# A change to a kernel

A Trainium2 kernel in Tile. Each change is traced through the code before it is run; then its result is given, and at the end why.

## The inputs

From the reference program:

~~~python
kernel_name = 'mk_conv_seq_d2_conv_nhwc256_1bb9ec'
~~~

The reference program's inputs, by name, type and shape:

~~~text
x: float32 [4, 64, 64, 256]
L0_conv_Wq: float32 [256, 32]
L0_conv_bq: float32 [32]
L0_conv_Wk: float32 [256, 32]
L0_conv_bk: float32 [32]
L0_conv_Wv: float32 [256, 256]
L0_conv_bv: float32 [256]
L0_conv_gamma: float32 []
L1_conv_w_perc: float32 [768, 1, 3, 3]
L1_conv_b_perc: float32 [768]
L1_conv_w_up1: float32 [512, 768, 1, 1]
L1_conv_b_up1: float32 [512]
L1_conv_w_up2: float32 [256, 512, 1, 1]
L1_conv_b_up2: float32 [256]
L1_conv_w_qkv: float32 [768, 256]
L1_conv_b_qkv: float32 [768]
~~~

## The kernel

This version passes the check below. Parts that the changes do not touch are left out, as marked.

~~~python
from contextlib import ExitStack
from itertools import chain
import concourse.bass as bass
import concourse.tile as tile
from concourse import mybir
from concourse.masks import make_identity
from concourse._compat import with_exitstack
F32 = mybir.dt.float32
AF = mybir.ActivationFunctionType
ALU = mybir.AluOpType
AX = mybir.AxisListType
PSUM = bass.MemoryType.PSUM
P = 128
B, H, W, C = 4, 64, 64, 256
N = H * W
CQK = C // 8
CH = C // P
HP, WP = H + 2, W + 2
NB = 512
RB = NB // W
NBLK = N // NB
NT = N // P
TPB = NB // P
TAPS = 9
KR, KW = 4, W // 2
HALO = KR // 2
QR, QW = KR + 2, KW + 1
UP = KR // 2 + 1
MULT = 3
NPC = MULT * CH
HID = 2 * C
NHC = HID // P
NEG = -1.0e30
GRP = P // CQK
NG = NT // GRP
NSLOT = B * NBLK
WATCH_MAX = 1.0e22
LAG_PERC, LAG_HID, LAG_ATT = 2, 3, 5
# ... lines 39 to 58 left out
):
    nc = tc.nc
    const = ctx.enter_context(tc.tile_pool(name="const", bufs=1))
    def loaded(src, name, shape=None, queue=None):
        t = const.tile(list(shape or src.shape), F32, tag=name, name=name)
        (queue or nc.sync).dma_start(out=t, in_=src)
        return t
    ones = const.tile([P, P], F32, tag="ones", name="ones")
    watched = const.tile([P, NB], F32, tag="watched", name="watched")
    bad = const.tile([P, 1], mybir.dt.int32, tag="bad", name="bad")
    def unshifted():
        fctx = ExitStack()
        pool = fctx.enter_context(tc.tile_pool(name="fast", bufs=1))
        psum = fctx.enter_context(tc.tile_pool(name="fastp", bufs=1, space=PSUM))
        def tile_of(shape, tag, name, bufs=1):
            return pool.tile(shape, F32, tag=tag, name=name, bufs=bufs)
        def bank(tag, name):
            return psum.tile([P, NB], F32, tag=tag, name=name, bufs=2)
        turns = ["m"]
        def job_bank(name):
            turns.append(turns.pop(0))
            return bank("m", name) if turns[-1] == "m" else turns[-1]
        xp = pool.tile([P, CH, HP * WP], F32, tag="xp", name="xp")
        xv = xp.rearrange("p c (h w) -> p c h w", w=WP)
        def renew(slot, cs=slice(0, CH)):
            b, g = divmod(slot, NBLK)
            at = slice((1 + g * RB) * WP, (1 + (g + 1) * RB) * WP)
            nc.sync.dma_start(out=xp[:, cs, at], in_=x[b, :, cs, at])
        wqk = pool.tile([P, CH, 2, CQK], F32, tag="wqk", name="wqk")
        nc.scalar.dma_start(out=wqk, in_=w_qk)
# ... lines 89 to 94 left out
        bqk2 = pool.tile([P, 1], F32, tag="bqk2", name="bqk2")
# ... lines 96 to 100 left out
        renew(3)
        nc.gpsimd.memset(ones, 1.0)
        nc.gpsimd.memset(watched, 0.0)
        for c in range(CH):
            nc.gpsimd.memset(xp[:, c, 0:WP], 0.0)
            nc.gpsimd.memset(xp[:, c, (HP - 1) * WP :], 0.0)
        near = pool.tile([P, 2, QR, QW], F32, tag="near", name="near")
# ... lines 108 to 120 left out
        ident = pool.tile([P, P], F32, tag="ident", name="ident")
        make_identity(nc, ident)
        def watch(values):
            nc.gpsimd.tensor_tensor(watched, watched, values, ALU.add)
        queries, keys, values, staged = {}, {}, {}, {}
# ... lines 126 to 152 left out
        def project_qk(s):
# ... lines 154 to 161 left out
            st = tile_of([P, NB], "st", f"st_{s}")
# ... lines 163 to 169 left out
            for r in range(2):
# ... lines 171 to 178 left out
                if s + r:
                    nc.sync.dma_start(
                        out=packed[:, bass.ts(s + r, NB)], in_=st[at : at + CQK, :]
                    )
        def project_v(s, pair, tag="m"):
            xc = staged[s]
            if pair == 0:
                values[s] = tile_of([P, TPB, C], "v", f"v_{s}", NBLK + 1)
            ps = bank(tag, f"v_{s}_{pair}")
            for i in range(2):
                for kin in range(CH):
                    nc.tensor.matmul(
                        ps[:, i * C : (i + 1) * C],
                        lhsT=xc[:, kin, bass.ts(2 * pair + i, P)], rhs=wv[:, kin, :],
                        start=(kin == 0), stop=(kin == CH - 1),
                    )
            nc.vector.tensor_tensor(
                values[s][:, 2 * pair : 2 * pair + 2, :],
                ps.rearrange("p (t c) -> p t c", c=C),
                bv.unsqueeze(1).to_broadcast([P, 2, C]),
                ALU.add,
            )
        def projections(s):
            pair = [lambda: project_qk(s)] if s % 2 == 0 else []
            return pair + [lambda: project_v(s, 0), lambda: project_v(s, 1)]
        def spread_queries(s):
            queries[s] = tile_of([P, NB], "qa", f"qa_{s}", 2)
            for j in range(GRP):
                nc.sync.dma_start(
                    out=queries[s][j * CQK : (j + 1) * CQK, :],
                    in_=packed[:, bass.ts(s, NB)],
                )
        energies, weights, sums, accs = {}, {}, {}, {}
        def energy(s, G):
            e = psum.tile([P, GRP, NB], F32, tag="e", name=f"e_{s}_{G}", bufs=1)
            key = keys[s - s % NBLK + G]
            for j in range(GRP):
                rows = slice(j * CQK, (j + 1) * CQK)
                nc.tensor.matmul(
                    e[:, j, :], lhsT=key[rows, :], rhs=queries[s][rows, :],
                    start=True, stop=True,
                )
            energies[s, G] = e
        def weight(s, G, half):
            p = tile_of([P, 2, NB], "p", f"p_{s}_{G}_{half}", 3)
            nc.scalar.activation(p, energies[s, G][:, 2 * half : 2 * half + 2, :], AF.Exp)
            weights[s, G, half] = p
        def product(s, G, half):
            p = weights[s, G, half]
            first = G == 0 and half == 0
            if first:
                accs[s] = [bank("acc", f"acc_{s}_{c}") for c in range(CH)]
            v = values[s - s % NBLK + G]
            for i in range(2):
# ... lines 233 to 238 left out
        def add_up(s, G, half):
            p = weights[s, G, half]
            if G == 0 and half == 0:
                sums[s] = tile_of([P, 2, NB], "den", f"den_{s}")
                nc.vector.tensor_copy(sums[s], p)
                return
            den = sums[s]
            nc.vector.tensor_tensor(den, den, p, ALU.add)
            if G == NG - 1 and half == 1:
                nc.vector.tensor_tensor(den[:, 0, :], den[:, 0, :], den[:, 1, :], ALU.add)
        def finish(s, parts=((0, RB),)):
            g = s % NBLK
            den, acc = sums.pop(s), accs.pop(s)
            dps = bank("m", f"dps_{s}")
            nc.tensor.matmul(dps, lhsT=ones, rhs=den[:, 0, :], start=True, stop=True)
            rden = tile_of([P, NB], "rden", f"rden_{s}", 2)
            os = [tile_of([P, NB], "o", f"o_{s}_{c}", 3) for c in range(CH)]
            for r0, r1 in parts:
                n = slice(r0 * W, r1 * W)
                nc.vector.reciprocal(rden[:, n], dps[:, n])
                for c, o in enumerate(os):
                    nc.vector.scalar_tensor_tensor(
                        o[:, n], acc[c][:, n], gam[:, 0:1], rden[:, n], ALU.mult, ALU.mult
                    )
                for c, o in enumerate(os):
                    dst = xv[:, c, 1 + g * RB + r0 : 1 + g * RB + r1, 1 : 1 + W]
                    nc.vector.tensor_tensor(
                        dst, o[:, n].rearrange("p (h w) -> p h w", w=W), dst, ALU.add
                    )
                if r1 == RB:
                    watch(den[:, 0, :])
                    watch(rden)
                    for o in os:
                        watch(o)
                yield
        percs, hids, hs = {}, {}, {}
        NPERC = NPC + 3
        def spare(name):
            return tile_of([P, TPB, C], "v", name, NBLK + 1).rearrange(
                "p (a t) c -> p a (t c)", a=2
            )
        def perceive(s, parts):
            g = s % NBLK
            ahead = s >= NSLOT - LAG_PERC
            percs.setdefault(s, {})
            def begin(i):
                if not ahead:
                    perc = tile_of([P, NB], "perc", f"perc_{s}_{i}", NPERC)
                else:
                    if i % 2 == 0:
                        percs[s, i] = spare(f"perc_{s}_{i}")
                    perc = percs[s, i - i % 2][:, i % 2, :]
                percs[s][i] = perc
                tap_of(i, 0, 0, RB)
            def tap_of(i, tap, r0, r1):
                half, j = divmod(i, MULT)
                dy, dx = divmod(tap, 3)
                acc = percs[s][i].rearrange("p (h w) -> p h w", w=W)[:, r0:r1, :]
                win = xv[:, half, g * RB + dy + r0 : g * RB + dy + r1, dx : dx + W]
                wt = wperc[:, half, j, tap : tap + 1]
                if tap == 0:
                    nc.scalar.activation(
                        acc, win, AF.Identity, bias=bperc[:, half, j : j + 1], scale=wt
                    )
                else:
                    nc.vector.scalar_tensor_tensor(acc, win, wt, acc, ALU.mult, ALU.add)
            for i, taps, r0, r1 in parts:
                if taps[0] == 0:
                    if i not in percs[s]:
                        begin(i)
                    if ahead and i + 1 < NPC:
                        begin(i + 1)
                for tap in taps:
                    if tap > 0:
                        tap_of(i, tap, r0, r1)
                        yield
        whole = [(i, range(TAPS), 0, RB) for i in range(NPC)]
        LOW = TAPS - 3
# ... lines 317 to 320 left out
        lower = [(i, range(LOW, TAPS), RB - 1, RB) for i in range(NPC)]
        def hidden(s, d):
            if d == 0:
                hids[s] = tile_of([P, NHC, NB], "hid", f"hid_{s}")
            ps = job_bank(f"hid_{s}_{d}")
            for i in range(NPC):
                nc.tensor.matmul(
                    ps, lhsT=wup1[:, i, bass.ts(d, P)], rhs=percs[s][i],
                    start=(i == 0), stop=(i == NPC - 1),
                )
            nc.scalar.activation(hids[s][:, d, :], ps, AF.Gelu, bias=bup1[:, d : d + 1])
        def below(s):
            hs[s] = tile_of([P, CH, 2, HALO + RB, KW], "h", f"h_{s}", 3)
            if s == 0:
                nc.vector.memset(hs[s][:, :, :, :HALO, :], 0.0)
            else:
                nc.scalar.copy(hs[s][:, :, :, :HALO, :], hs[s - 1][:, :, :, RB:, :])
            if s == NSLOT:
                nc.vector.memset(hs[s][:, :, :, HALO : 2 * HALO, :], 0.0)
        def pixels(s, c):
            return hs[s][:, c, :, HALO:, :].rearrange("p a h w -> p h a w")
        def update(s, c):
            g = s % NBLK
            if c == 0:
                below(s)
            ps = job_bank(f"dx_{s}_{c}")
            for d in range(NHC):
                nc.tensor.matmul(
# ... lines 349 to 351 left out
            for half in range(2):
                cols = slice(half * KW, (half + 1) * KW)
                nc.vector.scalar_tensor_tensor(
# ... lines 355 to 357 left out
                    xv[:, c, 1 + g * RB : 1 + (g + 1) * RB, 1 + cols.start : 1 + cols.stop],
                    ALU.add, ALU.add,
                )
        guides, lvs, near_ws, lsums, lrdens, pads, spares, results = [], {}, {}, {}, {}, {}, {}, {}
        wg = pool.tile([P, CH, C], F32, tag="wg", name="wg")
        small = pool.tile([P, 2 * CH + 1], F32, tag="small", name="small")
        bg, wc, bc = small[:, :CH], small[:, CH : 2 * CH], small[0:1, 2 * CH :]
        def combine_steps():
            names, ws, turned = ("wq", "wk"), [], []
            for i, name in enumerate(names):
                w = tile_of([P, CH, C], "perc", f"{name}_in", NPERC)
                nc.sync.dma_start(out=w, in_=w_qkv[:, :, i * C : (i + 1) * C])
                ws.append(w)
            yield
            for name, w in zip(names, ws):
                t = tile_of([P, CH, C], "perc", f"{name}_turned", NPERC)
                ps = job_bank(f"{name}_turning")
                for d in range(CH):
                    for kin in range(CH):
# ... lines 377 to 380 left out
                nc.vector.tensor_copy(t, ps.rearrange("p (d c) -> p d c", c=C))
                turned.append(t)
                yield
            wq, wk = turned
            ps = job_bank("wg")
# ... lines 386 to 410 left out
            nc.vector.tensor_copy(small[:, : 2 * CH], ps[:, : 2 * CH])
            nc.vector.tensor_scalar(bc, ps[0:1, 4:5], -(C**-0.5), None, ALU.mult)
            yield
        def guide(s, i):
            if s == 0 and i == 0:
                guides.append(tile_of([P, CH, UP + RB, W], "lq", "lq"))
                nc.vector.memset(guides[0][:, :, :UP, :], 0.0)
            elif i == 0:
                nc.scalar.copy(guides[0][:, :, :UP, :], guides[0][:, :, RB:, :])
            ps = job_bank(f"g_{s}_{i}")
            for kin in range(CH):
                nc.tensor.matmul(
# ... lines 423 to 425 left out
            nc.scalar.activation(
                guides[0][:, i, UP:, :].rearrange("p h w -> p (h w)"), ps, AF.Identity,
                bias=bg[:, i : i + 1],
            )
        def border(s):
            g = s % NBLK
            ps = job_bank(f"c_{s}")
            row = {0: 0, NBLK - 1: RB - 1}.get(g)
            n_side = 2 * RB
            parts = [
                (slice(half * RB, (half + 1) * RB), lambda h, half=half: h[:, :, half, half * (KW - 1)])
                for half in range(2)
            ]
            if row is not None:
                parts.append((slice(n_side, n_side + W), lambda h: h[:, row]))
            for to, of in parts:
                for kin in range(CH):
                    nc.tensor.matmul(
                        ps[0:1, to], lhsT=wc[:, kin : kin + 1], rhs=of(pixels(s, kin)),
                        start=(kin == 0), stop=(kin == CH - 1),
                    )
            n = parts[-1][0].stop
            if s < NSLOT - 1:
                pad = tile_of([1, 2 * RB + W], "pad", f"pad_{s}")
            else:
                pads["last"] = tile_of([P, NB], "st", f"pad_{s}")
                nc.gpsimd.memset(pads["last"], 0.0)
                pad = pads["last"][0:1, : 2 * RB + W]
            nc.scalar.activation(pad[:, :n], ps[0:1, :n], AF.Exp, bias=bc, scale=-(C**-0.5))
            nc.gpsimd.tensor_scalar(pad[:, :n], pad[:, :n], 3.0, None, ALU.mult)
            pads[s] = pad
            if s == NSLOT - 1:
                ends = both(pad)[1][:, 0 : W : W - 1]
                nc.gpsimd.tensor_scalar(ends, ends, 2.0 / 3.0, None, ALU.mult)
        def keys_of(s, t, half, kin):
            return hs[s][:, kin, half, t * KR : (t + 1) * KR, :].rearrange("p h w -> p (h w)")
        def local_values(s, t):
            ps = job_bank(f"lv_{s}_{t}")
            for half in range(2):
                for kin in range(CH):
# ... lines 466 to 468 left out
                        start=(kin == 0), stop=(kin == CH - 1),
                    )
            for half in range(2):
                if s < NSLOT:
                    lvs[s, t, half] = tile_of([P, C], "lv", f"lv_{s}_{t}_{half}", 8)
                else:
                    if not half:
                        pair = spare(f"lv_{s}")
                    lvs[s, t, half] = pair[:, half, :C]
                lv = lvs[s, t, half]
                nc.vector.tensor_tensor(lv, ps[:, half * C : (half + 1) * C], blv, ALU.add)
                if s >= NSLOT - 1:
                    square = tile_of([P, 2, NB], "den", f"lv_{s}_{t}_{half}_2")[:, 0, :C]
                    nc.gpsimd.tensor_tensor(square, lv, lv, ALU.mult)
                    nc.gpsimd.tensor_tensor(watched[:, :C], watched[:, :C], square, ALU.add)
        def pieces(s):
            return (
                ((s, 0), slice(0, 3), slice(3, 6)),
                ((s, 1), slice(1, 7), slice(0, 6)),
                ((s + 1, 0), slice(5, 8), slice(0, 3)),
            )
        def columns(half):
            return slice(half * (KW - 1), half * (KW - 1) + QW)
        def scores(s, half):
            g = s % NBLK
            ps = job_bank(f"s_{s}_{half}")
            tiles, rows, top = (2, QR, 0) if s < NSLOT else (1, UP, RB)
            n = tiles * rows * QW
            for t in range(tiles):
                for kin in range(CH):
                    nc.tensor.matmul(
                        ps[:, t * QR * QW : t * QR * QW + rows * QW].rearrange(
                            "p (h w) -> p h w", w=QW
                        ),
                        lhsT=keys_of(s, t, half, kin),
                        rhs=guides[0][:, kin, top + t * KR : top + t * KR + rows, columns(half)],
                        start=(kin == 0), stop=(kin == CH - 1),
                    )
            if s < NSLOT - 1:
                p = tile_of([P, 2 * QR * QW], f"lp{half}", f"lp_{s}_{half}", 2)
            else:
                if not half:
                    spares[s] = spare(f"lp_{s}")
                p = spares[s][:, half, : 2 * QR * QW]
            near_ws[s, half] = p.rearrange("p (t h w) -> p t h w", t=2, w=QW)
            nc.scalar.activation(p[:, :n], ps[:, :n], AF.Exp, scale=C**-0.5)
            engine = nc.vector if s >= NSLOT - 2 else nc.gpsimd
            pv = p[:, :n].rearrange("p (t n) -> p t n", t=tiles)
            mask = near[:, half, :rows, :].rearrange("p h w -> p (h w)")
            engine.tensor_tensor(
                pv, pv, mask.unsqueeze(1).to_broadcast([P, tiles, rows * QW]), ALU.mult
            )
            if g == 0:
                nc.gpsimd.memset(p[P // 2 :, : UP * QW], 0.0)
                if s < NSLOT:
                    nc.gpsimd.memset(p[: P // 2, UP * QW : QR * QW], 0.0)
            if s >= NSLOT - 1:
                nc.gpsimd.tensor_tensor(watched[:, :n], watched[:, :n], p[:, :n], ALU.add)
        def both(pad):
            side, line = pad[:, : 2 * RB], pad[:, 2 * RB : 2 * RB + W]
            return side.rearrange("p (w h) -> p h w", w=2), line
        def local_sum(s):
            g = s % NBLK
            t = tile_of([P, NB], "lsum", f"lsum_{s}")
            tv = t.rearrange("p (h w) -> p h w", w=W)
            engine = nc.vector if s >= NSLOT - 2 else nc.gpsimd
            engine.memset(t, 0.0)
            for half in range(2):
                for (block, t_), rows, of in pieces(s):
                    to = tv[:, rows, columns(half)]
                    engine.tensor_tensor(to, to, near_ws[block, half][:, t_, of, :], ALU.add)
            one = t[0:1, :].rearrange("p (h w) -> p h w", w=W)
            side, line = both(pads.pop(s))
            edge = one[:, :, 0 : W : W - 1]
            nc.gpsimd.tensor_tensor(edge, edge, side, ALU.add)
            for at, row in ((0, 0), (NBLK - 1, RB - 1)):
                if g == at:
                    ends = line[:, 0 : W : W - 1]
                    nc.gpsimd.tensor_scalar(ends, ends, 2.0 / 3.0, None, ALU.mult)
                    nc.gpsimd.tensor_tensor(one[:, row, :], one[:, row, :], line, ALU.add)
            watch(t)
            lsums[s] = t
        def local_denominator(s):
            ps = job_bank(f"ld_{s}")
            if s < NSLOT - 1:
                nc.tensor.matmul(ps, lhsT=ones, rhs=lsums.pop(s), start=True, stop=True)
            else:
                pv = ps.rearrange("p (h w) -> p h w", w=W)
                side, line = both(pads["last"])
                todo = [
                    (pv[:, rows, columns(half)], near_ws[block, half][:, t, of, :])
                    for half in range(2) for (block, t), rows, of in pieces(s)
                ]
                todo += [(pv[:, :, 0 : W : W - 1], side), (pv[:, RB - 1, :], line)]
                for i, (to, p) in enumerate(todo):
                    nc.tensor.matmul(
                        to, lhsT=ones, rhs=p, start=(i == 0), stop=(i == len(todo) - 1),
                        skip_group_check=True,
                    )
            lrdens[s] = tile_of([P, NB], "rden", f"lrden_{s}", 2)
            nc.vector.reciprocal(lrdens[s], ps)
            watch(lrdens[s])
        def local_product(s, c):
            b, g = divmod(s, NBLK)
            ps = job_bank(f"lo_{s}_{c}")
            pv = ps.rearrange("p (h w) -> p h w", w=W)
            todo = [(half, *piece) for half in range(2) for piece in pieces(s)]
            for i, (half, (block, t), rows, of) in enumerate(todo):
                nc.tensor.matmul(
                    pv[:, rows, columns(half)],
                    lhsT=lvs[block, t, half][:, bass.ts(c, P)],
                    rhs=near_ws[block, half][:, t, of, :],
                    start=(i == 0), stop=(i == len(todo) - 1), skip_group_check=True,
                )
            o = tile_of([P, NB], "o", f"lo_{s}_{c}", 3)
            nc.vector.tensor_tensor(o, ps, lrdens[s], ALU.mult)
            if s < NSLOT - 1:
                watch(o)
            engine, res = nc.gpsimd, o
            if s >= NSLOT - 2:
                if c == 0:
                    results[s] = tile_of([P, CH, NB], "xc", f"res_{s}", 2)
                engine, res = nc.vector, results[s][:, c, :]
            ov, rv = (t.rearrange("p (h a w) -> p h a w", a=2, w=KW) for t in (o, res))
            engine.tensor_tensor(rv, ov, pixels(s, c), ALU.add)
            nc.sync.dma_start(out=out[b, :, c, bass.ts(g, NB)], in_=res)
        def job(f, s, *args, n=NSLOT):
            return [lambda: f(s, *args)] if 0 <= s < n else []
        fetch(0)
        fetch(1)
        project_v(0, 0, "acc")
        project_qk(0)
        project_v(0, 1, "acc")
        for i in range(4, NBLK):
            renew(i)
# ... lines 604 to 614 left out
        wlv = pool.tile([P, CH, C], F32, tag="wlv", name="wlv")
        combine = combine_steps()
        def early(s):
            fetch(s)
            fetch(s + 1)
            project_qk(s)
# ... lines 621 to 623 left out
        for slot in range(NSLOT):
# ... lines 625 to 664 left out
            for point in range(points):
# ... lines 666 to 684 left out
                while stepped < min(n_steps, -(-(point + 1) * n_steps // (points - 2))):
                    next(conv, None)
                    stepped += 1
                if slot == 0 and point == NG:
                    next(combine)
                    blqk = loaded(b_lqk, "blqk")
                    wperc = loaded(w_perc, "wperc")
# ... lines 692 to 703 left out
            for _ in conv:
                pass
            if slot < NSLOT - 1:
                next(finish(slot))
        spread = psum.tile([P, GRP, NB], F32, tag="e", name="spread", bufs=1)
        turns[:] = [spread[:, 0], spread[:, 1], "m", spread[:, 2], spread[:, 3], "m"]
        last = NSLOT - 1
        conv = perceive(last, whole)
        def run(*jobs):
            for f, s, *args, steps in jobs:
                f(s, *args)
                for _ in range(steps):
                    next(conv, None)
        finishing = finish(last, ((0, 1), (1, RB)))
        next(finishing)
        run((guide, last - 2, 0, 0), (guide, last - 2, 1, 0))
        for _ in perceive(last - 1, lower):
            pass
        next(finishing)
        run(
            (scores, last - 2, 0, 1), (scores, last - 2, 1, 1), (local_sum, last - 3, 0),
            (hidden, last - 1, 0, 6), (hidden, last - 1, 1, 6), (local_denominator, last - 3, 0),
            (hidden, last - 1, 2, 6), (local_product, last - 3, 0, 1), (hidden, last - 1, 3, 6),
            (local_product, last - 3, 1, 1), (border, last - 2, 0), (update, last - 1, 0, 4),
            (update, last - 1, 1, 4), (local_values, last - 1, 0, 2), (guide, last - 1, 0, 2),
            (local_values, last - 1, 1, 2), (guide, last - 1, 1, 2), (scores, last - 1, 0, 2),
            (scores, last - 1, 1, 2), (local_sum, last - 2, 0),
        )
        for _ in conv:
            pass
        run(
            (hidden, last, 0, 0), (hidden, last, 1, 0), (local_denominator, last - 2, 0),
            (hidden, last, 2, 0), (local_product, last - 2, 0, 0), (hidden, last, 3, 0),
            (local_product, last - 2, 1, 0), (border, last - 1, 0), (update, last, 0, 0),
            (update, last, 1, 0), (below, NSLOT, 0), (local_values, last, 0, 0),
            (guide, last, 0, 0), (local_values, last, 1, 0), (guide, last, 1, 0),
            (local_values, NSLOT, 0, 0), (border, last, 0),
            (scores, last, 0, 0), (scores, last, 1, 0), (local_sum, last - 1, 0),
            (scores, NSLOT, 0, 0), (scores, NSLOT, 1, 0), (local_denominator, last - 1, 0),
            (local_product, last - 1, 0, 0), (local_product, last - 1, 1, 0),
            (local_denominator, last, 0), (local_product, last, 0, 0), (local_product, last, 1, 0),
        )
        good = tile_of([P, 3], "good", "good")
        nc.vector.tensor_reduce(good[:, 0:1], watched, axis=AX.X, op=ALU.add)
        nc.vector.tensor_scalar(good[:, 1:2], good[:, 0:1], -WATCH_MAX, None, ALU.is_ge)
        nc.vector.scalar_tensor_tensor(
            good[:, 2:3], good[:, 0:1], WATCH_MAX, good[:, 1:2], ALU.is_le, ALU.mult
        )
        ps = bank("m", "good_sum")
        nc.tensor.matmul(ps[:, :1], lhsT=ones, rhs=good[:, 2:3], start=True, stop=True)
        nc.vector.tensor_scalar(bad, ps[:, :1], P - 0.5, None, ALU.is_lt)
        fctx.close()
        return wv, bv, gam, wperc, bperc, wup1, bup1, wup2, bup2, blqk, blv
    def shifted():
        sctx = ExitStack()
        own = sctx.enter_context(tc.tile_pool(name="own", bufs=1))
        xpool = sctx.enter_context(tc.tile_pool(name="x", bufs=2))
        ps_acc = sctx.enter_context(tc.tile_pool(name="ps_acc", bufs=4, space=PSUM))
        ps_e = sctx.enter_context(tc.tile_pool(name="ps_e", bufs=2, space=PSUM))
        ps_m = sctx.enter_context(tc.tile_pool(name="ps_m", bufs=2, space=PSUM))
        def bank(pool, tag, name):
            return pool.tile([P, NB], F32, tag=tag, name=name)
        def load_x(b):
            t = xpool.tile([P, CH, HP * WP], F32, tag="xp", name=f"xps_{b}")
            nc.sync.dma_start(out=t, in_=x[b])
            return t
        wqk = own.tile([P, CH, 2, CQK], F32, tag="wqk", name="wqk")
        nc.scalar.dma_start(out=wqk, in_=w_qk)
        wqkv = own.tile([P, CH, 3 * C], F32, tag="wqkv", name="wqkv")
        nc.scalar.dma_start(out=wqkv, in_=w_qkv)
        bqk = own.tile([CQK, 2], F32, tag="bqk", name="bqk")
        nc.scalar.dma_start(out=bqk, in_=b_qk)
        ident = own.tile([P, P], F32, tag="ident", name="ident")
        make_identity(nc, ident)
        zrow = own.tile([P, WP], F32, tag="zrow", name="zrow")
        nc.gpsimd.memset(zrow, 0.0)
        mask = own.tile([P, 4, WP], F32, tag="mask", name="mask")
        nc.gpsimd.memset(mask, 0.0)
        for half in range(2):
# ... lines 783 to 792 left out
        def layer0_shifted(b, xp, pool, ppool):
            xv = xp.rearrange("p c (h w) -> p c h w", w=WP)
            def tokens(kin, row, rows):
                return xv[:, kin, 1 + row : 1 + row + rows, 1 : 1 + W]
            qa = pool.tile([CQK + 1, N], F32, tag="qa", name=f"qas_{b}")
            ka = pool.tile([CQK + 1, N], F32, tag="ka", name=f"kas_{b}")
            v = pool.tile([P, NT, C], F32, tag="v", name=f"vs_{b}")
            nc.gpsimd.memset(ka[CQK : CQK + 1, :], 1.0)
            for g in range(NBLK):
                cols = bass.ts(g, NB)
                xc = ppool.tile([P, CH, NB], F32, tag="xc", name=f"xcs_{b}_{g}", bufs=2)
# ... lines 804 to 834 left out
            def max_step(g, step):
                i, chunk = divmod(step, NBLK)
                if step == 0:
                    maxes[g] = ppool.tile(
# ... lines 839 to 848 left out
            def max_end(g):
                nmx = ppool.tile([P, TPB], F32, tag="nmx", name=f"nmxs_{b}_{g}", bufs=2)
                nc.vector.reduce_max(nmx, maxes.pop(g), axis=AX.X, negate=True)
                ps = bank(ps_m, "m", f"mrows_{b}_{g}")
                for i in range(TPB):
                    nc.tensor.transpose(ps[:1, bass.ts(i, P)], nmx[:, i : i + 1], ident)
                nc.scalar.copy(qa[CQK : CQK + 1, bass.ts(g, NB)], ps[:1, :])
# ... lines 856 to 858 left out
            for g in range(NBLK):
                acc = [bank(ps_acc, "acc", f"accs_{b}_{g}_{c}") for c in range(CH)]
                den = ppool.tile([P, NB], F32, tag="den", name=f"dens_{b}_{g}", bufs=2)
                for m in range(NT):
# ... lines 863 to 867 left out
                    p = ppool.tile([P, NB], F32, tag="p", name=f"ps_{b}_{g}_{m}", bufs=4)
# ... lines 869 to 884 left out
                rden = ppool.tile([P, NB], F32, tag="rden", name=f"rdens_{b}_{g}", bufs=1)
                nc.vector.reciprocal(rden, dps)
                for c in range(CH):
                    o = ppool.tile([P, NB], F32, tag="o", name=f"os_{b}_{g}_{c}", bufs=2)
# ... lines 889 to 895 left out
        def layer1_shifted(b, xp, pool):
            xv = xp.rearrange("p c (h w) -> p c h w", w=WP)
            hs, qs, ks, vbs, vas = {}, {}, {}, {}, {}
            def pointwise(k):
                perc = pool.tile([P, NPC, NB], F32, tag="perc", name=f"percs_{b}_{k}", bufs=2)
# ... lines 901 to 915 left out
                hid = pool.tile([P, NHC, NB], F32, tag="hid", name=f"hids_{b}_{k}", bufs=2)
# ... lines 917 to 924 left out
                h = pool.tile([P, CH, NB], F32, tag="h", name=f"hs_{b}_{k}", bufs=3)
# ... lines 926 to 940 left out
            def project(k):
                h = hs[k]
                q = pool.tile([P, CH, NB], F32, tag="q", name=f"qs_{b}_{k}", bufs=2)
                kk = pool.tile([P, CH, RB, WP], F32, tag="k", name=f"ks_{b}_{k}", bufs=3)
# ... lines 945 to 959 left out
                vb = pool.tile([P, TPB, C], F32, tag="vb", name=f"vbs_{b}_{k}", bufs=3)
# ... lines 961 to 977 left out
            def outer_values(k):
                va = pool.tile([P, TPB, C], F32, tag="va", name=f"vas_{b}_{k}", bufs=1)
# ... lines 980 to 991 left out
            def local_attention(k):
                va, vb, q = outer_values(k), vbs[k], qs[k]
                oT = [bank(ps_acc, "acc", f"oTs_{b}_{k}_{c}") for c in range(CH)]
                for t in range(TPB):
# ... lines 996 to 1012 left out
                    sm = pool.tile([P, 4 * WP], F32, tag="sm", name=f"sms_{b}_{k}_{t}", bufs=2)
# ... lines 1014 to 1017 left out
                    nmx = pool.tile([P, 1], F32, tag="nm1", name=f"nm1s_{b}_{k}_{t}", bufs=2)
                    nc.vector.reduce_max(nmx, sm, axis=AX.X, negate=True)
                    pe = pool.tile([P, 4, WP], F32, tag="pe", name=f"pes_{b}_{k}_{t}", bufs=2)
                    den = pool.tile([P, 1], F32, tag="den1", name=f"den1s_{b}_{k}_{t}", bufs=2)
# ... lines 1022 to 1024 left out
                    rden = pool.tile([P, 1], F32, tag="rd1", name=f"rd1s_{b}_{k}_{t}", bufs=2)
                    nc.vector.reciprocal(rden, den)
                    pn = pool.tile([P, 4, W], F32, tag="pn", name=f"pns_{b}_{k}_{t}", bufs=2)
# ... lines 1028 to 1035 left out
                    pTs = pool.tile([P, 2, P], F32, tag="pTs", name=f"pTss_{b}_{k}_{t}", bufs=2)
# ... lines 1037 to 1044 left out
                o = pool.tile([P, CH, NB], F32, tag="o1", name=f"o1s_{b}_{k}", bufs=2)
# ... lines 1046 to 1055 left out
        for b in range(B):
# ... lines 1057 to 1059 left out
            with tc.tile_pool(name=f"l0_{b}", bufs=1) as pool, tc.tile_pool(
# ... lines 1061 to 1063 left out
            with tc.tile_pool(name=f"l1_{b}", bufs=2) as pool:
# ... lines 1065 to 1070 left out
def kernel(**inputs):
# ... lines 1072 to 1075 left out
    def on_partitions(w):
        return w.reshape(-1, P, *w.shape[1:]).swapaxes(0, 1)
# ... lines 1078 to 1099 left out
    for name, v in laid.items():
        v = np.ascontiguousarray(v)
        arrays[f"in_{name}"] = v
        args.append(
            nc.dram_tensor(f"in_{name}", v.shape, mybir.dt.from_np(v.dtype), kind="ExternalInput").ap()
        )
    args.append(nc.dram_tensor("out_0", (B, P, CH, N), F32, kind="ExternalOutput").ap())
# ... lines 1107 to 1112 left out
~~~

## The check

Each version is built for the chip and then run in the instruction-level simulator with its race detector on. The run must end, and the outputs must be finite and agree with the reference within bounds. A version can fail by a data race, a semaphore race, a deadlock, NaN or inf, wrong values, a read of memory that it has not written, or a refusal by the build. The simulator fills memory that was never written with NaN and refuses most reads of bytes that still belong to an earlier tile. Tile gives a tile its slot at its first write; tiles of one tag take their slots in the order in which the code first writes them, while other ready work may be reordered; a deadlock over slots is found when the kernel is built.

## Change 1, to the kernel above

~~~diff
--- before.py
+++ after.py
@@ -70,6 +70,8 @@
         fctx = ExitStack()
         pool = fctx.enter_context(tc.tile_pool(name="fast", bufs=1))
         psum = fctx.enter_context(tc.tile_pool(name="fastp", bufs=1, space=PSUM))
+        ectx = ExitStack()
+        epsum = ectx.enter_context(tc.tile_pool(name="faste", bufs=1, space=PSUM))
         def tile_of(shape, tag, name, bufs=1):
             return pool.tile(shape, F32, tag=tag, name=name, bufs=bufs)
         def bank(tag, name):
@@ -77,7 +79,7 @@
         turns = ["m"]
         def job_bank(name):
             turns.append(turns.pop(0))
-            return bank("m", name) if turns[-1] == "m" else turns[-1]
+            return bank("m", name) if turns[-1] == "m" else turns[-1](name)
         xp = pool.tile([P, CH, HP * WP], F32, tag="xp", name="xp")
         xv = xp.rearrange("p c (h w) -> p c h w", w=WP)
         def renew(slot, cs=slice(0, CH)):
@@ -210,7 +212,7 @@
                 )
         energies, weights, sums, accs = {}, {}, {}, {}
         def energy(s, G):
-            e = psum.tile([P, GRP, NB], F32, tag="e", name=f"e_{s}_{G}", bufs=1)
+            e = epsum.tile([P, GRP, NB], F32, tag="e", name=f"e_{s}_{G}", bufs=1)
             key = keys[s - s % NBLK + G]
             for j in range(GRP):
                 rows = slice(j * CQK, (j + 1) * CQK)
@@ -265,12 +267,15 @@
                     nc.vector.tensor_tensor(
                         dst, o[:, n].rearrange("p (h w) -> p h w", w=W), dst, ALU.add
                     )
-                if r1 == RB:
-                    watch(den[:, 0, :])
-                    watch(rden)
-                    for o in os:
-                        watch(o)
+                if r1 < RB:
+                    yield
+            watch(den[:, 0, :])
+            if len(parts) > 1:
                 yield
+            watch(rden)
+            for o in os:
+                watch(o)
+            yield
         percs, hids, hs = {}, {}, {}
         NPERC = NPC + 3
         def spare(name):
@@ -358,7 +363,7 @@
                     xv[:, c, 1 + g * RB : 1 + (g + 1) * RB, 1 + cols.start : 1 + cols.stop],
                     ALU.add, ALU.add,
                 )
-        guides, lvs, near_ws, lsums, lrdens, pads, spares, results = [], {}, {}, {}, {}, {}, {}, {}
+        guides, lvs, near_ws, lsums, lrdens, late, results, totals = [], {}, {}, {}, {}, {}, {}, {}
         wg = pool.tile([P, CH, C], F32, tag="wg", name="wg")
         small = pool.tile([P, 2 * CH + 1], F32, tag="small", name="small")
         bg, wc, bc = small[:, :CH], small[:, CH : 2 * CH], small[0:1, 2 * CH :]
@@ -427,10 +432,16 @@
                 guides[0][:, i, UP:, :].rearrange("p h w -> p (h w)"), ps, AF.Identity,
                 bias=bg[:, i : i + 1],
             )
+        pad = pool.tile([P, 2 * RB + W], F32, tag="pad", name="pad")
+        nc.vector.memset(pad, 0.0)
+        pad_side = pad[:, : 2 * RB].rearrange("p (w h) -> p h w", w=2)
+        pad_line = pad[:, 2 * RB :]
+        DIRECT = NSLOT - LAG_HID - 1
+        def edge_row(s):
+            return {0: 0, NBLK - 1: RB - 1}.get(s % NBLK)
         def border(s):
-            g = s % NBLK
             ps = job_bank(f"c_{s}")
-            row = {0: 0, NBLK - 1: RB - 1}.get(g)
+            row = edge_row(s)
             n_side = 2 * RB
             parts = [
                 (slice(half * RB, (half + 1) * RB), lambda h, half=half: h[:, :, half, half * (KW - 1)])
@@ -445,17 +456,11 @@
                         start=(kin == 0), stop=(kin == CH - 1),
                     )
             n = parts[-1][0].stop
-            if s < NSLOT - 1:
-                pad = tile_of([1, 2 * RB + W], "pad", f"pad_{s}")
-            else:
-                pads["last"] = tile_of([P, NB], "st", f"pad_{s}")
-                nc.gpsimd.memset(pads["last"], 0.0)
-                pad = pads["last"][0:1, : 2 * RB + W]
-            nc.scalar.activation(pad[:, :n], ps[0:1, :n], AF.Exp, bias=bc, scale=-(C**-0.5))
-            nc.gpsimd.tensor_scalar(pad[:, :n], pad[:, :n], 3.0, None, ALU.mult)
-            pads[s] = pad
-            if s == NSLOT - 1:
-                ends = both(pad)[1][:, 0 : W : W - 1]
+            one = pad[0:1, :]
+            nc.scalar.activation(one[:, :n], ps[0:1, :n], AF.Exp, bias=bc, scale=-(C**-0.5))
+            nc.gpsimd.tensor_scalar(one[:, :n], one[:, :n], 3.0, None, ALU.mult)
+            if row is not None:
+                ends = one[:, n_side : n : W - 1]
                 nc.gpsimd.tensor_scalar(ends, ends, 2.0 / 3.0, None, ALU.mult)
         def keys_of(s, t, half, kin):
             return hs[s][:, kin, half, t * KR : (t + 1) * KR, :].rearrange("p h w -> p (h w)")
@@ -469,12 +474,12 @@
                         start=(kin == 0), stop=(kin == CH - 1),
                     )
             for half in range(2):
-                if s < NSLOT:
+                if s < NSLOT - 2:
                     lvs[s, t, half] = tile_of([P, C], "lv", f"lv_{s}_{t}_{half}", 8)
                 else:
                     if not half:
-                        pair = spare(f"lv_{s}")
-                    lvs[s, t, half] = pair[:, half, :C]
+                        late[s, t] = tile_of([P, NB], "perc", f"lv_{s}_{t}", NPERC)
+                    lvs[s, t, half] = late[s, t][:, half * C : (half + 1) * C]
                 lv = lvs[s, t, half]
                 nc.vector.tensor_tensor(lv, ps[:, half * C : (half + 1) * C], blv, ALU.add)
                 if s >= NSLOT - 1:
@@ -504,13 +509,15 @@
                         rhs=guides[0][:, kin, top + t * KR : top + t * KR + rows, columns(half)],
                         start=(kin == 0), stop=(kin == CH - 1),
                     )
-            if s < NSLOT - 1:
+            if s < NSLOT - 2:
                 p = tile_of([P, 2 * QR * QW], f"lp{half}", f"lp_{s}_{half}", 2)
             else:
-                if not half:
-                    spares[s] = spare(f"lp_{s}")
-                p = spares[s][:, half, : 2 * QR * QW]
-            near_ws[s, half] = p.rearrange("p (t h w) -> p t h w", t=2, w=QW)
+                if s < NSLOT or not half:
+                    late[s] = tile_of([P, NB], "perc", f"lp_{s}_{half}", NPERC)
+                p = late[s][:, : 2 * QR * QW]
+                if s == NSLOT:
+                    p = late[s][:, half * C : half * C + QR * QW]
+            near_ws[s, half] = p.rearrange("p (t h w) -> p t h w", h=QR, w=QW)
             nc.scalar.activation(p[:, :n], ps[:, :n], AF.Exp, scale=C**-0.5)
             engine = nc.vector if s >= NSLOT - 2 else nc.gpsimd
             pv = p[:, :n].rearrange("p (t n) -> p t n", t=tiles)
@@ -522,52 +529,50 @@
                 nc.gpsimd.memset(p[P // 2 :, : UP * QW], 0.0)
                 if s < NSLOT:
                     nc.gpsimd.memset(p[: P // 2, UP * QW : QR * QW], 0.0)
-            if s >= NSLOT - 1:
+            if s >= DIRECT:
                 nc.gpsimd.tensor_tensor(watched[:, :n], watched[:, :n], p[:, :n], ALU.add)
-        def both(pad):
-            side, line = pad[:, : 2 * RB], pad[:, 2 * RB : 2 * RB + W]
-            return side.rearrange("p (w h) -> p h w", w=2), line
         def local_sum(s):
-            g = s % NBLK
             t = tile_of([P, NB], "lsum", f"lsum_{s}")
             tv = t.rearrange("p (h w) -> p h w", w=W)
-            engine = nc.vector if s >= NSLOT - 2 else nc.gpsimd
-            engine.memset(t, 0.0)
+            nc.gpsimd.memset(t, 0.0)
             for half in range(2):
                 for (block, t_), rows, of in pieces(s):
                     to = tv[:, rows, columns(half)]
-                    engine.tensor_tensor(to, to, near_ws[block, half][:, t_, of, :], ALU.add)
+                    nc.gpsimd.tensor_tensor(to, to, near_ws[block, half][:, t_, of, :], ALU.add)
             one = t[0:1, :].rearrange("p (h w) -> p h w", w=W)
-            side, line = both(pads.pop(s))
             edge = one[:, :, 0 : W : W - 1]
-            nc.gpsimd.tensor_tensor(edge, edge, side, ALU.add)
-            for at, row in ((0, 0), (NBLK - 1, RB - 1)):
-                if g == at:
-                    ends = line[:, 0 : W : W - 1]
-                    nc.gpsimd.tensor_scalar(ends, ends, 2.0 / 3.0, None, ALU.mult)
-                    nc.gpsimd.tensor_tensor(one[:, row, :], one[:, row, :], line, ALU.add)
+            nc.gpsimd.tensor_tensor(edge, edge, pad_side[0:1], ALU.add)
+            row = edge_row(s)
+            if row is not None:
+                nc.gpsimd.tensor_tensor(one[:, row, :], one[:, row, :], pad_line[0:1], ALU.add)
             watch(t)
             lsums[s] = t
+        def local_total(s):
+            ps = bank("acc", f"ld_{s}") if s >= DIRECT else job_bank(f"ld_{s}")
+            totals[s] = ps
+            if s < DIRECT:
+                nc.tensor.matmul(ps, lhsT=ones, rhs=lsums.pop(s), start=True, stop=True)
+                return
+            pv = ps.rearrange("p (h w) -> p h w", w=W)
+            todo = [
+                (pv[:, rows, columns(half)], near_ws[block, half][:, t, of, :])
+                for half in range(2) for (block, t), rows, of in pieces(s)
+            ]
+            todo.append((pv[:, :, 0 : W : W - 1], pad_side))
+            if edge_row(s) is not None:
+                todo.append((pv[:, edge_row(s), :], pad_line))
+            for i, (to, p) in enumerate(todo):
+                nc.tensor.matmul(
+                    to, lhsT=ones, rhs=p, start=(i == 0), stop=(i == len(todo) - 1),
+                    skip_group_check=True,
+                )
+        def local_reciprocal(s):
+            lrdens[s] = tile_of([P, NB], "rden", f"lrden_{s}", 2)
+            nc.vector.reciprocal(lrdens[s], totals.pop(s))
+            watch(lrdens[s])
         def local_denominator(s):
-            ps = job_bank(f"ld_{s}")
-            if s < NSLOT - 1:
-                nc.tensor.matmul(ps, lhsT=ones, rhs=lsums.pop(s), start=True, stop=True)
-            else:
-                pv = ps.rearrange("p (h w) -> p h w", w=W)
-                side, line = both(pads["last"])
-                todo = [
-                    (pv[:, rows, columns(half)], near_ws[block, half][:, t, of, :])
-                    for half in range(2) for (block, t), rows, of in pieces(s)
-                ]
-                todo += [(pv[:, :, 0 : W : W - 1], side), (pv[:, RB - 1, :], line)]
-                for i, (to, p) in enumerate(todo):
-                    nc.tensor.matmul(
-                        to, lhsT=ones, rhs=p, start=(i == 0), stop=(i == len(todo) - 1),
-                        skip_group_check=True,
-                    )
-            lrdens[s] = tile_of([P, NB], "rden", f"lrden_{s}", 2)
-            nc.vector.reciprocal(lrdens[s], ps)
-            watch(lrdens[s])
+            local_total(s)
+            local_reciprocal(s)
         def local_product(s, c):
             b, g = divmod(s, NBLK)
             ps = job_bank(f"lo_{s}_{c}")
@@ -585,7 +590,7 @@
             if s < NSLOT - 1:
                 watch(o)
             engine, res = nc.gpsimd, o
-            if s >= NSLOT - 2:
+            if s >= DIRECT:
                 if c == 0:
                     results[s] = tile_of([P, CH, NB], "xc", f"res_{s}", 2)
                 engine, res = nc.vector, results[s][:, c, :]
@@ -705,8 +710,11 @@
                 pass
             if slot < NSLOT - 1:
                 next(finish(slot))
-        spread = psum.tile([P, GRP, NB], F32, tag="e", name="spread", bufs=1)
-        turns[:] = [spread[:, 0], spread[:, 1], "m", spread[:, 2], spread[:, 3], "m"]
+        ectx.close()
+        spread = fctx.enter_context(tc.tile_pool(name="fasts", bufs=1, space=PSUM))
+        def spread_bank(name):
+            return spread.tile([P, NB], F32, tag="s", name=name, bufs=GRP)
+        turns[:] = [spread_bank, spread_bank, "m"]
         last = NSLOT - 1
         conv = perceive(last, whole)
         def run(*jobs):
@@ -721,27 +729,30 @@
             pass
         next(finishing)
         run(
-            (scores, last - 2, 0, 1), (scores, last - 2, 1, 1), (local_sum, last - 3, 0),
-            (hidden, last - 1, 0, 6), (hidden, last - 1, 1, 6), (local_denominator, last - 3, 0),
-            (hidden, last - 1, 2, 6), (local_product, last - 3, 0, 1), (hidden, last - 1, 3, 6),
-            (local_product, last - 3, 1, 1), (border, last - 2, 0), (update, last - 1, 0, 4),
-            (update, last - 1, 1, 4), (local_values, last - 1, 0, 2), (guide, last - 1, 0, 2),
-            (local_values, last - 1, 1, 2), (guide, last - 1, 1, 2), (scores, last - 1, 0, 2),
-            (scores, last - 1, 1, 2), (local_sum, last - 2, 0),
+            (scores, last - 2, 0, 0), (scores, last - 2, 1, 0),
+            (hidden, last - 1, 0, 6), (hidden, last - 1, 1, 6), (hidden, last - 1, 2, 6),
+            (local_total, last - 3, 0), (border, last - 2, 0), (hidden, last - 1, 3, 6),
+            (update, last - 1, 0, 4), (update, last - 1, 1, 4), (local_values, last - 1, 0, 2),
+            (guide, last - 1, 0, 2), (local_values, last - 1, 1, 2), (guide, last - 1, 1, 2),
+            (scores, last - 1, 0, 2), (scores, last - 1, 1, 2), (local_total, last - 2, 0),
+            (border, last - 1, 0),
         )
         for _ in conv:
             pass
+        next(finishing)
         run(
-            (hidden, last, 0, 0), (hidden, last, 1, 0), (local_denominator, last - 2, 0),
-            (hidden, last, 2, 0), (local_product, last - 2, 0, 0), (hidden, last, 3, 0),
-            (local_product, last - 2, 1, 0), (border, last - 1, 0), (update, last, 0, 0),
-            (update, last, 1, 0), (below, NSLOT, 0), (local_values, last, 0, 0),
-            (guide, last, 0, 0), (local_values, last, 1, 0), (guide, last, 1, 0),
-            (local_values, NSLOT, 0, 0), (border, last, 0),
-            (scores, last, 0, 0), (scores, last, 1, 0), (local_sum, last - 1, 0),
-            (scores, NSLOT, 0, 0), (scores, NSLOT, 1, 0), (local_denominator, last - 1, 0),
-            (local_product, last - 1, 0, 0), (local_product, last - 1, 1, 0),
-            (local_denominator, last, 0), (local_product, last, 0, 0), (local_product, last, 1, 0),
+            (hidden, last, 0, 0), (local_reciprocal, last - 3, 0), (hidden, last, 1, 0),
+            (local_product, last - 3, 0, 0), (local_product, last - 3, 1, 0),
+            (local_reciprocal, last - 2, 0), (hidden, last, 2, 0),
+            (local_product, last - 2, 0, 0), (hidden, last, 3, 0), (local_product, last - 2, 1, 0),
+            (update, last, 0, 0), (update, last, 1, 0), (below, NSLOT, 0),
+            (local_values, last, 0, 0), (guide, last, 0, 0), (local_values, last, 1, 0),
+            (guide, last, 1, 0), (local_values, NSLOT, 0, 0),
+            (scores, last, 0, 0), (scores, last, 1, 0), (local_total, last - 1, 0),
+            (border, last, 0), (scores, NSLOT, 0, 0), (scores, NSLOT, 1, 0),
+            (local_reciprocal, last - 1, 0), (local_product, last - 1, 0, 0),
+            (local_total, last, 0), (local_reciprocal, last, 0), (local_product, last - 1, 1, 0),
+            (local_product, last, 0, 0), (local_product, last, 1, 0),
         )
         good = tile_of([P, 3], "good", "good")
         nc.vector.tensor_reduce(good[:, 0:1], watched, axis=AX.X, op=ALU.add)
~~~

### Trace

1. Hunks in order.
 - A PSUM pool `faste` is added on its own `ectx`; `energy` takes tag `e` from it.
 - `job_bank` calls `turns[-1](name)`.
 - `finish` moves `watch(rden)` and `watch(o)` behind a second yield when there are two parts.
 - `pads`/`spares`/`both` go; `late`, `totals`, and one persistent `pad` [128, 80] come in, with `edge_row` and `DIRECT` = 32-3-1 = 28.
 - `border` writes row 0 of `pad`.
 - `local_values` and `scores` for s >= 30 use tag `perc` (9 slots).
 - `local_sum` runs on GpSimd only; `local_denominator` splits into `local_total` (tag `acc` from 28) and `local_reciprocal`.
 - Results for s >= 28 go through `xc`.
 - `ectx.close()` comes before pool `fasts` (tag `s`, 4 banks); the tail is reordered.

2. PSUM space. `m` has 2 banks, `acc` 2 and `e` 4, making 8. After `ectx.close()`, `fasts` takes 4 in place of `e`. The pools opened in `unshifted` are `fast`, `fastp`, `faste`, so the close is last-in first-out. Energies are read only by `weight`, needed by products that precede `finish(last)`. A later pool over the same banks is ordered by Tile's tracking, and with `faste` closed first eight banks are never exceeded.

3. `finish`. With one part, r1 = 8 = RB skips the inner yield, all watches are traced, and the single `next` reaches the final yield. With two parts: the first `next` ends after rows 0–1, the second after part two and `watch(den)`, and the third does `watch(rden)` and both `o`. The third `next(finishing)` stands before the second run, hence before `lrden_29` needs `rden_31`'s slot and before `lo_28_*` need `o` slots. No `rden` or `o` wait points at later code.

4. `pad` contents. `nc.vector.memset(pad, 0.0)` covers all 128 partitions, and `border` changes only `pad[0:1, :n]`. With `ones` as lhsT the column sum is therefore row 0. On an edge row n = 80 and `one[:, 16:80:63]` names columns 16 and 79, the old ends. On other rows columns 16..79 may be stale, but `pad_line` is read only under `edge_row(s) is not None`. The shapes are [128, 8, 2] against `pv[:, :, 0:64:63]`, and [128, 64] against one row.

5. Could `border(s+1)` overwrite `pad` before s is read? In the tail: `local_total` 28, `border` 29, `local_total` 29, `border` 30, `local_total` 30, `border` 31, `local_total` 31. Traced dependencies keep each read before the next write. The loop's order is left out (lines 625 to 664). The old tail traces `local_sum(last-3)` before `border(last-2)`, which is consistent with a safe loop order, but the loop order itself cannot be confirmed.

6. `scores` shapes. For s = 30, 31, n = 2*6*33 = 396 in a 512-wide tile. For s = 32, p is 198 wide at 0 or 256, ending at 454; the rearrange gives t = 1 and n = 99. `pieces(31)` reads (32, 0), rows 0:3, exactly the 99 columns written; `memset` on partitions 64.. is within them. No unwritten column is read.

7. `local_total` direct. The six pieces cover rows 0:3, 1:7, 5:8 with columns 0:33 and 31:64, all 512 elements. The first matmul has start; the Trainium skill's PSUM page states that start clears the bits of the whole bank × quadrants, after which clear elements are overwritten and set ones added. All later ones lack start, and each group has an `acc` bank to itself. Values equal the old sum through `lsum`.

8. `acc` has 2 slots: `ld_28` and `ld_29` follow `acc_31_0/1`, whose last readers are in the second `next(finishing)`. `ld_30` follows `ld_28`, read by `local_reciprocal(28)`; `ld_31` follows `ld_29`. Both reciprocals are traced earlier, which closes this tag.

9. `perc` slots. Tiles in first-write order: lv_30_0, lv_30_1, lp_30_0, lp_30_1, lv_31_0, lv_31_1, lv_32_0, lp_31_0, lp_31_1, lp_32_0. That is ten tiles on nine slots. Slots 30 and 31 of `perceive` use `spare`, and the tail begins hidden work at 30, so older perc tiles are free. At `scores(32, 0)` all nine are held, because lv_30 and lp_30 are read by `local_product(30, c)`, traced later. Does lp_32_0 wait on something that waits on lp_32_0?

10. Releasing lv_30_0 needs the matmuls of `local_product(30, 0)` and `(30, 1)`. Their inputs are lvs 30, 31 and near_ws 30, 31, none from 32. Banks: turns s, s, m put `border(31)` on m, the two `scores(32)` on s, s, `prod(30,0)` on m, `prod(30,1)` on s. The scores(32) matmuls can fill two s banks and sit there; `scores(31)` banks are freed by their Exp into lp_31, which already has slots, so `prod(30,1)` gets an s bank. `prod(30,0)` gets m after `lv_32`'s add.

11. Other links. `local_total(31)`, traced between the two products, needs lp_32 and uses `acc`, not s, so it does not precede `prod(30,1)` in any tag. The `watched` chain on GpSimd stops at lp_32, holding `watch(lrden_30)` and `watch(lo_30_0)`; these hold an `rden` and `o` slots but no operand of the product matmuls. Since other ready work may be scheduled ahead, both products issue, lv_30_0 is released, and lp_32_0 gets its slot. This is a stall that resolves unless the scheduler refuses to pass `local_total(31)` on TensorE.

12. Remaining tags. `lv` holds 28 and 29, exactly 8. `lp0`/`lp1` hold 28 and 29. `h_32` needs h_29, whose last reader `local_product(29, 1)` precedes `below(NSLOT)`; h_31 needs h_28, read by products 28, also earlier. `xc`: res_30 waits for res_28's output DMA. `den` squares wait for `watch(den)`, traced in step two of `finishing`. Each wait names earlier work.

13. Operands. GpSimd touches only SBUF tiles here; `ones` against `pad` is fp32 from SBUF; reciprocal has one PSUM input. `watched[:, :396]` fits 512 columns, and adding scores 28 to 30 to it stays far below 1e22 for ordinary weights.

14. Weighing: no wrong value or unwritten read appears. The riskiest new access is lp_32_0 as tenth tile on nine `perc` slots; it closes because `lhsT=lvs[block, t, half]...` in `local_product(30, c)` reads nothing of block 32. The forecast is a pass, with a slot deadlock at build as the main alternative.

Verdict before the run: it passes the check (chance of passing: 70 in 100).

### Result

The version deadlocked.

~~~text
DeadlockException: Deadlock detected!
Tile lp_32_0_13003 (needed by I-13004, InstActivation from kernel.py::521) is waiting for a slot of tag 'perc' of pool 'fast' (bufs=9); all of that tag's slots are held by lp_30_0_12766, lp_30_1_12777, lp_31_0_12969, lp_31_1_12978, lv_30_0_12732, lv_30_1_12750, lv_31_0_12918, lv_31_1_12937, lv_32_0_12955.
If the tiles on a line above must be live at the same time, raise bufs= for their tag or give some of them another tag.
  line 1118, in kernel: with tile.TileContext(nc) as tc:
~~~

## Trying a fix

The message says `lp_32_0`, first written by the Exp of `scores(NSLOT, 0)`, finds all nine `perc` slots held. Counted from the code: `local_values` takes five tiles for 30, 31 and 32, `scores` takes four for 30 and 31, and `lp_32_0` is the tenth, while `NPERC` is NPC + 3 = 9. The last readers of the lv_30 and lp_30 tiles are in `local_product(last - 1, c)`, traced after this write; those of 31 and 32 come later still, and some also read block 32. Step 9 made this count; step 11 relied on the products running ahead, and the build found no such schedule. The line that sends `scores(NSLOT)` to `perc` sets it off. A tenth place is needed: tag `st` is free after the last `project_qk`, holds [P, NB], and needs no extra SBUF.

~~~diff
--- before.py
+++ after.py
@@ -513,6 +513,8 @@
                 p = tile_of([P, 2 * QR * QW], f"lp{half}", f"lp_{s}_{half}", 2)
             else:
-                if s < NSLOT or not half:
+                if s < NSLOT:
                     late[s] = tile_of([P, NB], "perc", f"lp_{s}_{half}", NPERC)
+                elif not half:
+                    late[s] = tile_of([P, NB], "st", f"lp_{s}_{half}")
                 p = late[s][:, : 2 * QR * QW]
                 if s == NSLOT:
~~~

Nine late tiles then share nine `perc` slots, and `lp_32_0` waits only for the `st` tile of the last `project_qk`, whose DMA readers are traced long before. The shape equals that tag's, so the space total stays. Both halves still share one tile at columns 0 and 256. The other tail tags wait on readers traced earlier. The remaining risk is a second wait or a race in the new tail that the deadlock hid; a pass is likelier. Chance of passing: 80 in 100.

The patched version passed the check.

The run confirms that moving `lp_32_0` off `perc` clears the deadlock and that tag `st` can hold it; the patched version was not run on a chip. The patch cures the fault and gives up no part of the change. It does not show why the products were not moved ahead. That `st` is free after the last `project_qk`, and that its "DMA readers are traced long before", rests on left-out lines: the loop's calls are not printed.

## Why change 1 failed

A slot is free only when every reader of its tile has been scheduled, and the code traces those readers behind the tenth first write. Tile may in general move ready work ahead, but `unshifted()` is traced inside `tc.manual_schedule()`, where each engine issues its instructions in the order written.

Why the products stayed behind is not printed. A likely link is `(local_total, last, 0)`: it stands between the two products and needs near_ws of block 32, so it could hold `local_product(30, 1)` on TensorE. That product must run before any block-30 slot is freed.

Before the change, `perc` held none of these late tiles. Local values below NSLOT had the eight `lv` slots, scores below NSLOT - 1 had `lp0` and `lp1`, and the rest came from `spare`, on tag `v` with NBLK + 1 slots.

The deciding rule: tiles whose last traced readers are all still to come are sure of their slots when there are as many slots as tiles. With fewer, the build succeeds only if the last reader of one of them can run ahead of the next first write.

On a chip. The build stops while the instructions are being ordered, so no program exists and nothing reaches a chip.

The trace in hindsight. Step 9 counted the tiles rightly. Step 11 then closed the wait with "Since other ready work may be scheduled ahead, both products issue". That took for granted a freedom to reorder that `tc.manual_schedule()` around `unshifted()` takes away, although the step itself named an exception, a scheduler that "refuses to pass `local_total(31)` on TensorE". Step 14 repeated the false closure ("it closes because") and ranked the deadlock second.

In step 3, the first `next` covers row 0 only, since the part is `(0, 1)`, not "rows 0–1".

To carry over. When a change moves late tiles onto a shared tag, count in traced order the tiles whose last reader is still to come at each first write. If that count exceeds bufs, do not close the step on the scheduler being free to move a later reader ahead.
